# A change to a kernel

A Trainium2 kernel in raw Bass. Each change is traced through the code before it is run; then its result is given, and at the end why.

## The inputs

From the reference program:

~~~python
kernel_name = 'mk_conv_preact_d1_conv_nchw128_r2_94fca1'
~~~

The reference program's inputs, by name, type and shape:

~~~text
x: float32 [4, 64, 128, 128]
L0_conv_w_qkv: float32 [192, 64]
L0_conv_b_qkv: float32 [192]
L0_conv_w_dw: float32 [192, 1, 3, 3]
L0_conv_b_dw: float32 [192]
L0_conv_temperature: float32 [4, 1, 1]
L0_conv_w_mlp: float32 [64, 64]
L0_conv_b_mlp: float32 [64]
L0_conv_w_proj: float32 [64, 64]
L0_conv_b_proj: float32 [64]
~~~

## The kernel

This version passes the check below. Parts that the changes do not touch are left out, as marked.

~~~python
from contextlib import ExitStack
import numpy as np
import concourse.bass as bass
from concourse import mybir
ALU = mybir.AluOpType
ACT = mybir.ActivationFunctionType
F32 = mybir.dt.float32
AX_X = mybir.AxisListType.X
B, C, H, W = 4, 64, 128, 128
HEADS, WS = 4, 8
HW = WS * WS
QKV = 3 * C
P = 2 * C
PAIRS = B // 2
TAPS = 9
EPS = 1e-5
BAND = 2 * WS
BANDS = H // BAND
CHUNKS = PAIRS * BANDS
COLS = W // WS
HALF = C // 2
NW = 4 * COLS
BATCH = 4
BATCHES = COLS // BATCH
STEPS = CHUNKS * BATCHES
PATCH = WS + 2
NPATCH = PATCH * PATCH
EDGES = 9
K = NPATCH + EDGES
FIXED = NPATCH + 3
TOP = FIXED + 3
PIECE = 12
PIECES = QKV // PIECE
WIDE = 2 * BATCH
STAT_ROWS = 512 // W
STATS = H // STAT_ROWS
SPLIT = 16
GATES = 3
LOOKS = (2, 2, 1, 1)
NEG = -3.0e38
TAP_ROWS = 32
PX = 2
TILES = P // TAP_ROWS
BUILDS = HW // (PX * TILES)
def band_of(n):
    return n if n < BANDS else CHUNKS - 1 - n
def rows_used(n):
    return TOP if band_of(n) == 0 else K if band_of(n) == BANDS - 1 else FIXED
def units():
    order = [("mean", 0), ("var", 0)]
    order += [("dw", 0, v) for v in range(3 * HALF // SPLIT)]
    for i in range(STEPS):
        order += fillers(i)
    return {name: at for at, name in enumerate(order)}
def fillers(i):
    n, a = i // BATCHES + 1, i % BATCHES
    if n == CHUNKS:
        return []
    if a < 2:
        fill = [("mix", n, g) for g in range(8 * a, 8 * a + 8)]
    else:
        fill = [("dw", n, v) for v in range(3 * (a - 2), 3 * (a - 2) + 3)]
    if (n, a) == (BANDS - 1, 0):
        fill += [("mean", 1)]
    if (n, a) == (BANDS - 1, 1):
        fill += [("var", 1)]
    return fill
def gates_in(i):
    return (0, 1) if i == 0 else (i + 1, i + 2) if i % 2 and i + 2 < STEPS else ()
def gelus_in(i):
    a = i % BATCHES
    return (0, 1) if i == 0 else (i, i + 1) if a == 2 else gates_in(i) if a == 3 else ()
def looks_until(i):
    return min(i // BATCHES * sum(LOOKS) + sum(LOOKS[:i % BATCHES]), STATS)
def build(nc, x, taps, hot, edges, weights, out):
    with ExitStack() as ctx:
        def sb(name, shape, dt=F32):
            return ctx.enter_context(nc.sbuf_tensor(name, shape, dt))
        def psum(name, shape):
            return ctx.enter_context(nc.psum_tensor(name, shape, F32))
        def sem(name):
            return ctx.enter_context(nc.semaphore(name))
# ... lines 83 to 85 left out
        staged = sb("staged", [P, 2, BAND, W])
        T = sb("T", [P, BAND + 2, W + 2])
        patches = sb("patches", [P, 2, COLS, NPATCH])
        seen = sb("seen", [P, 2, STAT_ROWS, W])
        scores = sb("scores", [P, WIDE, C])
        probs_t = sb("probs_t", [P, WIDE, C])
        v_t = sb("v_t", [P, BATCH * P])
        gate = sb("gate", [P, GATES, 2, BATCH, HW])
        neg_max = sb("neg_max", [P, WIDE])
        total = sb("total", [P, WIDE])
        inv_total = sb("inv_total", [P, WIDE])
        stats = sb("stats", [P, STATS, 6])
        mean_var = sb("mean_var", [P, 2])
# ... lines 99 to 101 left out
        sizes = (P, P, HW, 2 * P, QKV, C, HW, 1)
        consts = sb("consts", [P, sum(sizes)])
        at = [sum(sizes[:n]) for n in range(len(sizes) + 1)]
        ident, group_mean, mlp, proj, w1, other_head, b_mlp, b_proj = (
            consts[:, at[n]:at[n + 1]] for n in range(len(sizes)))
        tap_w = sb("tap_w", [P, 3, QKV])
        hot_b = patches[:].rearrange("p b w k -> p (b w k)")[:, 0:BUILDS * PX * K].rearrange("p (x k) -> p x k", k=K)
        loaded = qkv[:].rearrange("p a k w c -> p (a k w c)").rearrange("p (r w) -> p r w", w=W)
        first = [loaded[:, n * BAND:(n + 1) * BAND] for n in range(6)] + [staged[:, n] for n in range(2)]
        unit_ps = psum("unit_ps", [P, 4, 512])
        rest_ps = psum("rest_ps", [P, 4, 512])
        banks = [unit_ps, rest_ps]
        work = [unit_ps[:, 0:2], unit_ps[:, 2:4]]
        quarter = [half[:, 2 * m:2 * m + 2] for half in banks for m in range(2)]
        pair_ps = rest_ps[:, 0:2]
        turn_ps, proj_ps = pair_ps[:, 0], pair_ps[:, 1]
        score_ps = rest_ps[:, 2:4]
        gate_ps = score_ps[:, :, BATCH * C:]
        x_in = [sem(f"x_in{n}") for n in range(BANDS)]
        x_last = sem("x_last")
        consts_in = sem("consts_in")
        taps_in = sem("taps_in")
        hot_in = sem("hot_in")
        edges_in = sem("edges_in")
# ... lines 126 to 131 left out
        full = [sem("full0"), sem("full1")]
        free = [sem("free0"), sem("free1")]
# ... lines 134 to 141 left out
        centred = sem("centred")
        deviated = sem("deviated")
        seen_done = sem("seen_done")
        patches_ready = sem("patches_ready")
        gate_done = sem("gate_done")
        scores_done = sem("scores_done")
        v_t_done = sem("v_t_done")
        mix_done = sem("mix_done")
        proj_done = sem("proj_done")
        masked = sem("masked")
        max_ready = sem("max_ready")
        shifted = sem("shifted")
        exp_ready = sem("exp_ready")
        total_ready = sem("total_ready")
        inv_ready = sem("inv_ready")
        probs_ready = sem("probs_ready")
        probs_t_ready = sem("probs_t_ready")
        v_t_ready = sem("v_t_ready")
        gate_biased = sem("gate_biased")
        gate_ready = sem("gate_ready")
        table_loaded = sem("table_loaded")
        mixed_ready = sem("mixed_ready")
        out_ready = sem("out_ready")
        number = units()
        halves = x.rearrange("(j b) c h w -> j (b c) h w", j=PAIRS)
        bands = out.rearrange("(j b) c h w -> j (b c) h w", j=PAIRS)
        def wait_full(engine, unit):
            engine.wait_ge(full[number[unit] % 2], number[unit] // 2 + 1)
        def wait_free(engine, unit):
            engine.wait_ge(free[number[unit] % 2], number[unit] // 2 + 1)
        def buffer(unit):
            return number[unit] % 2
        def band_rows(n):
            top = band_of(n) * BAND - 1
            return max(top, 0), min(top + BAND + 2, H), max(-top, 0)
        def evacuate_first(engine, copy, g):
            engine.wait_ge(first_full[g % 4], g // 4 + 1)
            copy(z[0:NPATCH, :, 4 * g:4 * g + 4].rearrange("p c (b t) -> p c b t", t=2),
                 quarter[g % 4][0:NPATCH, :, 0:2 * QKV].rearrange("p t (b c) -> p c b t", b=2)
                 ).then_inc(first_free[g % 4], 1)
        def evacuate_mix(engine, copy, n, g):
            unit = ("mix", n, g)
            wait_full(engine, unit)
            copy(z[0:NPATCH, :, 4 * g:4 * g + 4].rearrange("p c (b t) -> p c b t", t=2),
                 work[buffer(unit)][0:NPATCH, :, 0:2 * QKV].rearrange("p t (b c) -> p c b t", b=2)
                 ).then_inc(free[buffer(unit)], 1)
        def evacuate_dw(engine, copy, n, v):
            unit = ("dw", n, v)
            if n > 1:
                engine.wait_ge(v_t_done, (n - 1) * BATCHES)
            wait_full(engine, unit)
            kind, at = kind_of(v)
            copy(qkv[:, n % 2, kind, :, at:at + SPLIT],
                 work[buffer(unit)][:].rearrange("p a (c w) -> p w (a c)", w=NW)
                 ).then_inc(free[buffer(unit)], 1)
        def kind_of(v):
            return (2, 0, 1)[v // (HALF // SPLIT)], v % (HALF // SPLIT) * SPLIT
        block = ctx.enter_context(nc.Block())
        @block.sync
        def _(sp):
            def load_t(n):
                sp.wait_ge(patches_ready, n)
                lo, hi, to = band_rows(n)
                sp.dma_start(T[:, to:to + hi - lo, 1:1 + W], halves[n // BANDS, :, lo:hi, :]).then_inc(t_in, 16)
            def prefill(n):
                if n < 2:
                    sp.wait_ge(seen_done, 2 * BANDS)
                else:
                    sp.wait_ge(stored[n % 2], (n // 2) * 16)
                rows = slice(band_of(n) * BAND, (band_of(n) + 1) * BAND)
                sp.dma_start(staged[:, n % 2], halves[n // BANDS, :, rows, :]).then_inc(staged_in[n % 2], 16)
            def load_seen(i):
                for p in range(looks_until(i), looks_until(i + 1)):
                    if p >= 2:
                        sp.wait_ge(seen_done, 2 * BANDS + p - 1)
                    rows = slice(p * STAT_ROWS, (p + 1) * STAT_ROWS)
                    sp.dma_start(seen[:, p % 2], halves[1, :, rows, :]).then_inc(seen_in[p % 2], 16)
            def top_rows(which, p):
                wait_full(sp, ("dw", which * BANDS, 5))
                piece = slice(p * PIECE * NW, (p + 1) * PIECE * NW)
                sp.dma_start(z[FIXED:TOP].rearrange("p c w -> p (c w)")[:, piece],
                             edges[EDGES + 3 * which:EDGES + 3 * which + 3, piece]).then_inc(edges_in, 16)
            def store(n):
                sp.wait_ge(out_ready, (n + 1) * BATCHES)
                rows = slice(band_of(n) * BAND, (band_of(n) + 1) * BAND)
                sp.dma_start(bands[n // BANDS, :, rows, :], staged[:, n % 2]).then_inc(stored[n % 2], 16)
            for n in range(BANDS - 1):
                sp.dma_start(first[n], halves[0, :, n * BAND:(n + 1) * BAND, :]).then_inc(x_in[n], 16)
            sp.dma_start(first[-1][:, 0:BAND // 2], halves[0, :, H - BAND:H - BAND // 2, :]).then_inc(x_in[-1], 16)
            sp.dma_start(first[-1][:, BAND // 2:], halves[0, :, H - BAND // 2:, :]).then_inc(x_last, 16)
            sp.wait_ge(x_last, 16)
            sp.dma_start(z[NPATCH:K].rearrange("p c w -> p (c w)"), edges[0:EDGES]).then_inc(edges_in, 16)
# ... lines 234 to 252 left out
            for a in range(BATCHES):
                sp.wait_ge(out_ready, last * BATCHES + a + 1)
                columns = slice(a * BATCH * WS, (a + 1) * BATCH * WS)
                sp.dma_start(bands[PAIRS - 1, :, 0:BAND, columns],
                             staged[:, last % 2, :, columns]).then_inc(stored[last % 2], 16)
            sp.wait_ge(stored[0], 16 * (CHUNKS // 2))
            sp.wait_ge(stored[1], 16 * (CHUNKS // 2 - 1 + BATCHES))
        @block.gpsimd
        def _(pool):
            nc.gpsimd.memset(zeros[:], 0.0).then_inc(zeroed, 1)
        @block.scalar
        def _(act):
            act.dma_start(tap_w[:], taps).then_inc(taps_in, 16)
            act.dma_start(hot_b, hot).then_inc(hot_in, 16)
            act.dma_start(consts[:], weights).then_inc(consts_in, 16)
            def copy(to, of):
                return nc.scalar.activation(to, of, ACT.Copy)
            def evacuate_build(m):
                act.wait_ge(built, m + 1)
                px = PX * TILES
                copy(dw[0:K, :, m * px:(m + 1) * px].rearrange("p c (r x) -> p c r x", x=PX),
                     banks[m % 2][0:K, :, 0:PX * QKV].rearrange("p r (x c) -> p c r x", x=PX)).then_inc(dw_ready, 1)
            def deviation(pair):
                wait_free(act, ("var", pair))
                nc.scalar.activation(small[:, 3:4], small[:, 2:3], ACT.Sqrt).then_inc(deviated, 1)
            def exponent(i):
                act.wait_ge(shifted, i + 1)
                nc.scalar.activation(scores[:], scores[:], ACT.Exp).then_inc(exp_ready, 1)
            def v_up(i):
                act.wait_ge(v_t_done, i + 1)
                if i:
                    act.wait_ge(mix_done, i)
                nc.scalar.activation(v_t[:], turn_ps, ACT.Copy).then_inc(v_t_ready, 1)
            def gelu(j):
                act.wait_ge(gate_biased, j + 1)
                nc.scalar.activation(gate[:, j % GATES], gate[:, j % GATES], ACT.Gelu).then_inc(gate_ready, 1)
            def exp_table(k):
                if k:
                    act.wait_ge(table_loaded, k)
                nc.scalar.activation(small[:, 7:8], zeros[:, 0:1], ACT.Exp).then_inc(table_loaded, 1)
            for m in range(BUILDS):
                evacuate_build(m)
            act.wait_ge(zeroed, 1)
            nc.scalar.activation(small[:, 6:7], zeros[:, 0:1], ACT.Sqrt)
            act.wait_ge(x_in[0], 16)
            act.wait_ge(x_in[1], 16)
            copy(T[:, 1:, 1:1 + W], loaded[:, 0:BAND + 1]).then_inc(first_copied, 1)
            deviation(0)
            exp_table(0)
# ... lines 302 to 306 left out
            for i in range(STEPS):
                n, a = i // BATCHES + 1, i % BATCHES
                more = n < CHUNKS
                if a < 2:
                    if more:
                        evacuate_mix(act, copy, n, 8 * a)
                        evacuate_mix(act, copy, n, 8 * a + 1)
                    exponent(i)
                    v_up(i)
                    if more:
                        for g in range(8 * a + 2, 8 * a + 6):
                            evacuate_mix(act, copy, n, g)
                if a == 2:
                    v_up(i)
                    exponent(i)
                    if more:
                        evacuate_dw(act, copy, n, 0)
                if a == 3:
                    exponent(i)
                    if more:
                        evacuate_dw(act, copy, n, 3)
                    v_up(i)
                if (n, a) == (BANDS - 1, 2):
                    deviation(1)
                now = gelus_in(i)
                for j in now:
                    gelu(j)
                    if more and a == 3 and j == now[0]:
# ... lines 335 to 346 left out
        def _(dve):
            links = [0]
            def copy(to, of):
                return nc.vector.tensor_copy(to, of)
            def link(ins):
                links[0] += 1
                ins.then_inc(chain, 1)
                dve.wait_ge(chain, links[0])
            def aggregate(pair):
                dve.wait_ge(seen_done, 2 * BANDS + pair * STATS)
                nc.vector.bn_aggr(mean_var[:], stats[:].rearrange("p n k -> p (n k)")).then_inc(aggregated, 1)
            def centre(pair):
                unit = ("mean", pair)
                wait_full(dve, unit)
                mean = norm[:, pair, 0:1]
                nc.vector.tensor_copy(mean, work[buffer(unit)][:, 0, 0:1]).then_inc(free[buffer(unit)], 1)
                wait_free(dve, unit)
                link(nc.vector.tensor_tensor(small[:, 0:1], mean_var[:, 0:1], mean, ALU.subtract))
                nc.vector.scalar_tensor_tensor(small[:, 1:2], small[:, 0:1], small[:, 0:1], mean_var[:, 1:2],
                                               op0=ALU.mult, op1=ALU.add).then_inc(centred, 1)
            def variance(pair):
                unit = ("var", pair)
                wait_full(dve, unit)
                nc.vector.tensor_scalar(small[:, 2:3], work[buffer(unit)][:, 0, 0:1], EPS, None,
                                        ALU.add).then_inc(free[buffer(unit)], 1)
            def normaliser(pair):
                dve.wait_ge(deviated, pair + 1)
                link(nc.vector.reciprocal(small[:, 4:5], small[:, 3:4]))
                link(nc.vector.scalar_tensor_tensor(small[:, 5:6], small[:, 4:5], small[:, 4:5], small[:, 2:3],
                                                    op0=ALU.mult, op1=ALU.mult))
                link(nc.vector.tensor_scalar(small[:, 5:6], small[:, 5:6], -0.5, 1.5, ALU.mult, ALU.add))
                link(nc.vector.tensor_tensor(norm[:, pair, 1:2], small[:, 4:5], small[:, 5:6], ALU.mult))
            def pad(edge, pair):
                size = edge.shape[1] * edge.shape[2]
                over = zeros[:, 0:size] if size <= 2 * (BAND + 2) else zeros[:, 0:1].to_broadcast([P, size])
                over = over.rearrange("p (r c) -> p r c", r=edge.shape[1])
                link(nc.vector.tensor_scalar(edge, over, norm[:, pair, 0:1], None, ALU.add))
            def pads(n):
# ... lines 385 to 399 left out
                if n > 1:
                    wait_full(dve, ("mix", n - 1, COLS - 1))
            def normalise(n, b, at=0, size=COLS):
                pair = n // BANDS
                rows = T[:, b * WS:b * WS + PATCH, at * WS:]
                line = rows.ap[1][0]
                windows = bass.AP(rows.tensor, rows.offset, [rows.ap[0], [WS, size], [line, PATCH], [1, PATCH]])
                last = nc.vector.tensor_scalar(patches[:, b, at:at + size].rearrange("p w (r c) -> p w r c", r=PATCH),
                                               windows, norm[:, pair, 0:1], norm[:, pair, 1:2], ALU.subtract, ALU.mult)
                if b == 1:
                    last.then_inc(patches_ready if at + size == COLS else half_ready, 1)
            def look(p):
                dve.wait_ge(seen_in[p % 2], (p // 2 + 1) * 16)
                nc.vector.bn_stats(stats[:, p], seen[:, p % 2]).then_inc(seen_done, 1)
            def mix(i):
                dve.wait_ge(mix_done, i + 1)
                dve.wait_ge(gate_ready, i + 1)
                held = gate[:, i % GATES].rearrange("p b g y -> p b (g y)")
                nc.vector.tensor_tensor(held, pair_ps[:, :, 0:BATCH * HW], held, ALU.mult).then_inc(mixed_ready, 1)
            def scores_up(i):
                dve.wait_ge(scores_done, i + 1)
                if i:
                    dve.wait_ge(probs_t_ready, i)
                over = [P, 2, BATCH, C]
                nc.vector.tensor_tensor(scores[:].rearrange("p (h g) d -> p h g d", h=2),
                                        score_ps[:, :, 0:BATCH * C].rearrange("p h (g d) -> p h g d", d=C),
                                        other_head.unsqueeze(1).unsqueeze(1).to_broadcast(over),
                                        ALU.add).then_inc(masked, 1)
                dve.wait_ge(masked, i + 1)
                nc.vector.tensor_reduce(neg_max[:], scores[:], AX_X, ALU.max, negate=True).then_inc(max_ready, 1)
                dve.wait_ge(max_ready, i + 1)
                nc.vector.tensor_tensor(scores[:], scores[:], neg_max[:].unsqueeze(2).to_broadcast([P, WIDE, C]),
                                        ALU.add).then_inc(shifted, 1)
            def gate_up(j):
                dve.wait_ge(gate_done, j + 1)
                if j >= GATES:
                    dve.wait_ge(proj_done, j - GATES + 1)
                nc.vector.tensor_tensor(
                    gate[:, j % GATES], gate_ps.rearrange("p b (g y) -> p b g y", y=HW),
                    b_mlp.unsqueeze(1).unsqueeze(1).to_broadcast([P, 2, BATCH, HW]), ALU.add).then_inc(gate_biased, 1)
            def divide(i):
                dve.wait_ge(exp_ready, i + 1)
                nc.vector.tensor_reduce(total[:], scores[:], AX_X, ALU.add).then_inc(total_ready, 1)
                dve.wait_ge(total_ready, i + 1)
                nc.vector.reciprocal(inv_total[:], total[:]).then_inc(inv_ready, 1)
                dve.wait_ge(inv_ready, i + 1)
                nc.vector.tensor_tensor(scores[:], scores[:], inv_total[:].unsqueeze(2).to_broadcast([P, WIDE, C]),
                                        ALU.mult).then_inc(probs_ready, 1)
            def turn(i):
                dve.wait_ge(probs_ready, i + 1)
                if i:
                    dve.wait_ge(mix_done, i)
                nc.vector.transpose(probs_t[:].rearrange("p w d -> p (w d)"),
                                    scores[:].rearrange("p w d -> p (w d)")).then_inc(probs_t_ready, 1)
            def residual(i):
                n, a = i // BATCHES, i % BATCHES
                dve.wait_ge(proj_done, i + 1)
                dve.wait_ge(staged_in[n % 2], (n // 2 + 1) * 16)
                to = staged[:, n % 2, :, a * BATCH * WS:(a + 1) * BATCH * WS]
                nc.vector.scalar_tensor_tensor(to, proj_ps.rearrange("p (r c) -> p r c", r=BAND),
                                               b_proj, to, op0=ALU.add, op1=ALU.add).then_inc(out_ready, 1)
            dve.wait_ge(taps_in, 16)
            wide = tap_w
            nc.vector.tensor_tensor(wide[:, 0], wide[:, 0], wide[:, 1], ALU.mult).then_inc(taps_ready, 1)
            dve.wait_ge(taps_ready, 1)
            nc.vector.tensor_tensor(wide[:, 0], wide[:, 0], wide[:, 2], ALU.mult).then_inc(taps_ready, 1)
            for n in range(BANDS):
                dve.wait_ge(x_in[n], 16)
                for r in range(BAND // STAT_ROWS):
                    if n == BANDS - 1 and r == BAND // STAT_ROWS // 2:
                        dve.wait_ge(x_last, 16)
                    last = nc.vector.bn_stats(stats[:, n * (BAND // STAT_ROWS) + r],
                                              first[n][:, r * STAT_ROWS:(r + 1) * STAT_ROWS])
                last.then_inc(seen_done, 2)
            dve.wait_ge(consts_in, 16)
            aggregate(0)
# ... lines 476 to 489 left out
            for i in range(STEPS):
                n, a = i // BATCHES + 1, i % BATCHES
                if i:
                    mix(i - 1)
                if (n, a) == (BANDS - 1, 1):
                    centre(1)
                if (n, a) == (BANDS - 1, 2):
                    variance(1)
                scores_up(i)
                now = gates_in(i)
                if now:
                    gate_up(now[0])
                elif i:
                    residual(i - 1)
                divide(i)
                turn(i)
                if now:
                    if i:
                        residual(i - 1)
                    gate_up(now[1])
                if n < CHUNKS and a == 2:
                    evacuate_dw(dve, copy, n, 1)
                if (n, a) == (BANDS - 1, 2):
                    normaliser(1)
                if a == 2 and n + 1 < CHUNKS:
                    pads(n + 1)
# ... lines 516 to 525 left out
        def _(pe):
            def take(unit):
                if number[unit] > 1:
                    pe.wait_ge(free[buffer(unit)], number[unit] // 2)
                return work[buffer(unit)]
            def build_dw(m):
                if m > 1:
                    pe.wait_ge(dw_ready, m - 1)
                for x in range(PX):
                    for r in range(TILES):
                        rows = slice(r * TAP_ROWS, (r + 1) * TAP_ROWS)
                        last = nc.tensor.matmul(banks[m % 2][0:K, r, x * QKV:(x + 1) * QKV],
                                                hot_b[rows, m * PX + x, :], tap_w[rows, 0], start=True, stop=True)
                last.then_inc(built, 1)
            def idle_products(count):
                for _ in range(count):
                    nc.tensor.matmul(rest_ps[:, 0, 0:QKV], group_mean, w1, start=True, stop=True)
            def group_mean_of(pair):
                unit = ("mean", pair)
                to = take(unit)
                pe.wait_ge(aggregated, pair + 1)
                nc.tensor.matmul(to[:, 0, 0:1], group_mean, mean_var[:, 0:1], start=True,
                                 stop=True).then_inc(full[buffer(unit)], 1)
            def group_var_of(pair):
                unit = ("var", pair)
                to = take(unit)
                pe.wait_ge(centred, pair + 1)
                nc.tensor.matmul(to[:, 0, 0:1], group_mean, small[:, 1:2], start=True,
                                 stop=True).then_inc(full[buffer(unit)], 1)
            def mix_channels(n, g):
                unit = ("mix", n, g)
                to = take(unit)
                if g == 0:
                    pe.wait_ge(patches_ready, n + 1)
                mix_group(to, g).then_inc(full[buffer(unit)], 1)
            def mix_group(to, g):
                for b in range(2):
                    for t in range(2):
                        image = slice(t * C, (t + 1) * C)
                        last = nc.tensor.matmul(
                            to[0:NPATCH, t, b * QKV:(b + 1) * QKV],
                            patches[image, b, g], w1[image],
                            start=True, stop=True)
                return last
            def mix_first(g):
                if g >= 4:
                    pe.wait_ge(first_free[g % 4], g // 4)
                if g == 0:
                    pe.wait_ge(half_ready, 1)
                    wait_free(pe, ("mean", 0))
                    wait_free(pe, ("var", 0))
                if g == COLS // 2:
                    pe.wait_ge(patches_ready, 1)
                mix_group(quarter[g % 4], g).then_inc(first_full[g % 4], 1)
            def depthwise(n, v):
                unit = ("dw", n, v)
                to = take(unit)
                if v == 0 and n == 0:
                    for m in range(4):
                        pe.wait_ge(first_free[m], COLS // 4)
                if v == 0 and n:
                    wait_free(pe, ("mix", n, COLS - 2))
                    wait_free(pe, ("mix", n, COLS - 1))
                if v == 0:
                    pe.wait_ge(edges_in, 16 * (1 + PIECES * sum(n >= m for m in (BANDS - 1, CHUNKS - 1))))
                used = rows_used(n)
                kind, at = kind_of(v)
                for m in range(SPLIT):
                    for h in range(2):
                        c = kind * C + h * HALF + at + m
                        last = nc.tensor.matmul(to[h * HW:(h + 1) * HW, m // 8, m % 8 * NW:(m % 8 + 1) * NW],
                                                dw[0:used, c, :], z[0:used, c, :], start=True, stop=True)
                last.then_inc(full[buffer(unit)], 1)
            def fill(units):
                for unit in units:
                    if unit[0] == "mix":
                        mix_channels(*unit[1:])
                    elif unit[0] == "dw":
                        depthwise(*unit[1:])
                    elif unit[0] == "mean":
                        group_mean_of(unit[1])
                    else:
                        group_var_of(unit[1])
            def qkv_of(n):
                wait_free(pe, ("dw", n, 4))
                wait_free(pe, ("dw", n, 5))
            def windows(i, g):
                at = 4 * (i % BATCHES * BATCH + g)
                return qkv[:, i // BATCHES % 2, :, at:at + 4].rearrange("p k w c -> p k (w c)")
            def side(b, h):
                return slice((h ^ b) * HW, (h ^ b) * HW + HW)
            def score(i):
                if i:
                    pe.wait_ge(masked, i)
                    pe.wait_ge(gate_biased, max(j for m in range(i) for j in gates_in(m)) + 1)
                for g in range(BATCH):
                    q, k = windows(i, g)[:, 0], windows(i, g)[:, 1]
                    for b in range(2):
                        pair = slice(b * C, (b + 1) * C)
                        for h in range(2):
                            rows = slice(h * HW, (h + 1) * HW)
                            last = nc.tensor.matmul(score_ps[pair, h, g * C:(g + 1) * C], q[rows, pair], k[rows, pair],
                                                    start=True, stop=True)
                last.then_inc(scores_done, 1)
            def gates(j, i):
                pe.wait_ge(masked, i + 1)
                if j:
                    pe.wait_ge(gate_biased, j)
                if j // BATCHES > i // BATCHES:
                    wait_free(pe, ("dw", j // BATCHES, 0))
                    wait_free(pe, ("dw", j // BATCHES, 1))
                for g in range(BATCH):
                    for b in range(2):
                        for h in range(2):
                            rows = slice(h * HW, (h + 1) * HW)
                            last = nc.tensor.matmul(gate_ps[side(b, h), b, g * HW:(g + 1) * HW],
                                                    windows(j, g)[rows, 2, b * C:(b + 1) * C], mlp[rows],
                                                    start=True, stop=True)
                last.then_inc(gate_done, 1)
            def turn_v(i):
                if i:
                    pe.wait_ge(mixed_ready, i)
                for g in range(BATCH):
                    last = nc.tensor.transpose(pair_ps[:, 0, g * P:(g + 1) * P], windows(i, g)[:, 2], ident)
                last.then_inc(v_t_done, 1)
            def apply_probs(i):
                pe.wait_ge(v_t_ready, i + 1)
                pe.wait_ge(probs_t_ready, i + 1)
                if i:
                    pe.wait_ge(out_ready, i)
                for g in range(BATCH):
                    for h in range(2):
                        at = slice((2 * g + h) * HW, (2 * g + h + 1) * HW)
                        for b in range(2):
                            rows = slice(b * C, (b + 1) * C)
                            last = nc.tensor.matmul(pair_ps[side(b, h), b, g * HW:(g + 1) * HW],
                                                    probs_t[rows, h * BATCH + g, :], v_t[rows, at],
                                                    start=True, stop=True)
                last.then_inc(mix_done, 1)
            def project(i):
                pe.wait_ge(mixed_ready, i + 1)
                for b in range(2):
                    last = nc.tensor.matmul(proj_ps[:, b * 4 * HW:(b + 1) * 4 * HW], proj[:, b * P:(b + 1) * P],
                                            gate[:, i % GATES, b].rearrange("p g (r c) -> p r g c", c=WS),
                                            start=True, stop=True)
                last.then_inc(proj_done, 1)
            pe.wait_ge(hot_in, 16)
            pe.wait_ge(taps_ready, 2)
            for m in range(BUILDS):
                build_dw(m)
            pe.wait_ge(dw_ready, BUILDS)
            pe.wait_ge(consts_in, 16)
            idle_products(24)
            group_mean_of(0)
            group_var_of(0)
            idle_products(6)
            for g in range(COLS):
                mix_first(g)
            for v in range(6):
                depthwise(0, v)
            for i in range(STEPS):
                units_now = fillers(i)
                now = gates_in(i)
                cut = (2, 4, 6) if i % BATCHES < 2 else (0, 1, 3) if i % BATCHES == 2 else (1, 2, 3)
                if i % BATCHES == 0:
                    qkv_of(i // BATCHES)
                if i == 0:
                    fill(units_now[:cut[0]])
                score(i)
                if i:
                    fill(units_now[:cut[0]])
                if now:
                    gates(now[0], i)
                if i:
                    project(i - 1)
                turn_v(i)
                fill(units_now[cut[0]:cut[1]])
                if now:
                    gates(now[1], i)
                fill(units_now[cut[1]:cut[2]])
                apply_probs(i)
                fill(units_now[cut[2]:])
            project(STEPS - 1)
_ORDER = ("x", "taps", "hot", "edges", "weights")
def _hot():
    hot = np.zeros((TAP_ROWS, HW, K), np.float32)
    for y in range(WS):
        for x in range(WS):
            at = hot[:, y * WS + x]
            for tap in range(TAPS):
                dy, dx = divmod(tap, 3)
                at[tap, (y + dy) * PATCH + x + dx] = 1
                left, right = x == 0 and dx == 0, x == WS - 1 and dx == 2
                top, bottom = y == 0 and dy == 0, y == WS - 1 and dy == 2
                at[TAPS + tap, NPATCH:] = (1, -left, -right, -top, top and left, top and right,
                                           -bottom, bottom and left, bottom and right)
            at[2 * TAPS, NPATCH] = 1
    return hot.reshape(TAP_ROWS, BUILDS, TILES, PX, K).transpose(2, 0, 1, 3, 4).reshape(P, BUILDS * PX * K)
def _edges():
    w = np.arange(NW)
    g, b = w // 4, w // 2 % 2
    left, right, top, bottom = g == 0, g == COLS - 1, b == 0, b == 1
    top_rows = [top, top & left, top & right]
    rows = [w >= 0, left, right, *top_rows, bottom, bottom & left, bottom & right]
    rows += [w < 0] * 3 + top_rows
    return np.repeat(np.stack(rows)[:, None].astype(np.float32), QKV, 1).reshape(EDGES + 6, QKV * NW)
def _other_head():
    head = np.arange(P) % C // (C // HEADS)
    return np.where(head[:, None] == head[None, :C], 0.0, NEG).astype(np.float32)
def kernel(x, L0_conv_w_qkv, L0_conv_b_qkv, L0_conv_w_dw, L0_conv_b_dw, L0_conv_temperature, L0_conv_w_mlp,
# ... lines 736 to 738 left out
    def everywhere(row):
        return np.broadcast_to(row, (P, row.size))
# ... lines 741 to 750 left out
    proj = np.zeros((2, 2, HALF, 2, 2, C), f)
# ... lines 752 to 770 left out
    for name in _ORDER:
        a = np.ascontiguousarray(arrays[name])
        given[f"in_{name}"] = a
        args.append(nc.dram_tensor(f"in_{name}", a.shape, mybir.dt.from_np(a.dtype), kind="ExternalInput").ap())
    args.append(nc.dram_tensor("out_y", (B, C, H, W), F32, kind="ExternalOutput").ap())
# ... lines 776 to 778 left out
~~~

## The check

Each version is built for the chip and then run in the instruction-level simulator with its race detector on. The run must end, and the outputs must be finite and agree with the reference within bounds. A version can fail by a data race, a semaphore race, a deadlock, NaN or inf, wrong values, a read of memory that it has not written, or a refusal by the build. The simulator fills memory that was never written with NaN and refuses most reads of bytes that still belong to an earlier tile.

## Change 1, to the kernel above

~~~diff
--- before.py
+++ after.py
@@ -50,7 +50,11 @@
     order = [("mean", 0), ("var", 0)]
     order += [("dw", 0, v) for v in range(3 * HALF // SPLIT)]
     for i in range(STEPS):
-        order += fillers(i)
+        fill, turns = fillers(i), turns_in(i)
+        if i == 0:
+            order += fill[:2] + turns + fill[2:]
+        else:
+            order += [*fill[:1], *fill[1:2], *turns, *fill[2:]]
     return {name: at for at, name in enumerate(order)}
 def fillers(i):
     n, a = i // BATCHES + 1, i % BATCHES
@@ -65,11 +69,13 @@
     if (n, a) == (BANDS - 1, 1):
         fill += [("var", 1)]
     return fill
+def turns_in(i):
+    return [("turn", j) for j in (i + 2, i)] if i % BATCHES < 2 else []
 def gates_in(i):
-    return (0, 1) if i == 0 else (i + 1, i + 2) if i % 2 and i + 2 < STEPS else ()
+    return [i + 2, i + 3] if i % 2 == 0 and i + 2 < STEPS else []
 def gelus_in(i):
     a = i % BATCHES
-    return (0, 1) if i == 0 else (i, i + 1) if a == 2 else gates_in(i) if a == 3 else ()
+    return (0, 1) if i == 0 else (i, i + 1) if a == 2 else (i + 1, i + 2) if a == 3 and i + 2 < STEPS else ()
 def looks_until(i):
     return min(i // BATCHES * sum(LOOKS) + sum(LOOKS[:i % BATCHES]), STATS)
 def build(nc, x, taps, hot, edges, weights, out):
@@ -89,7 +95,7 @@
         seen = sb("seen", [P, 2, STAT_ROWS, W])
         scores = sb("scores", [P, WIDE, C])
         probs_t = sb("probs_t", [P, WIDE, C])
-        v_t = sb("v_t", [P, BATCH * P])
+        v_t = sb("v_t", [P, 2, BATCH * P])
         gate = sb("gate", [P, GATES, 2, BATCH, HW])
         neg_max = sb("neg_max", [P, WIDE])
         total = sb("total", [P, WIDE])
@@ -105,6 +111,8 @@
         ident, group_mean, mlp, proj, w1, other_head, b_mlp, b_proj = (
             consts[:, at[n]:at[n + 1]] for n in range(len(sizes)))
         tap_w = sb("tap_w", [P, 3, QKV])
+        late_v_t = tap_w[:].rearrange("p k c -> p (k c)")[:, 0:BATCH * P]
+        v_ts = [v_t[:, 0], v_t[:, 0], v_t[:, 1], late_v_t]
         hot_b = patches[:].rearrange("p b w k -> p (b w k)")[:, 0:BUILDS * PX * K].rearrange("p (x k) -> p x k", k=K)
         loaded = qkv[:].rearrange("p a k w c -> p (a k w c)").rearrange("p (r w) -> p r w", w=W)
         first = [loaded[:, n * BAND:(n + 1) * BAND] for n in range(6)] + [staged[:, n] for n in range(2)]
@@ -114,9 +122,9 @@
         work = [unit_ps[:, 0:2], unit_ps[:, 2:4]]
         quarter = [half[:, 2 * m:2 * m + 2] for half in banks for m in range(2)]
         pair_ps = rest_ps[:, 0:2]
-        turn_ps, proj_ps = pair_ps[:, 0], pair_ps[:, 1]
+        mix_ps, proj_ps = pair_ps[:, :, 0:BATCH * HW], pair_ps[:, :, BATCH * HW:]
         score_ps = rest_ps[:, 2:4]
-        gate_ps = score_ps[:, :, BATCH * C:]
+        gate_ps = [proj_ps, score_ps[:, :, BATCH * C:]]
         x_in = [sem(f"x_in{n}") for n in range(BANDS)]
         x_last = sem("x_last")
         consts_in = sem("consts_in")
@@ -145,7 +153,7 @@
         patches_ready = sem("patches_ready")
         gate_done = sem("gate_done")
         scores_done = sem("scores_done")
-        v_t_done = sem("v_t_done")
+        half_done = sem("half_done")
         mix_done = sem("mix_done")
         proj_done = sem("proj_done")
         masked = sem("masked")
@@ -156,7 +164,6 @@
         inv_ready = sem("inv_ready")
         probs_ready = sem("probs_ready")
         probs_t_ready = sem("probs_t_ready")
-        v_t_ready = sem("v_t_ready")
         gate_biased = sem("gate_biased")
         gate_ready = sem("gate_ready")
         table_loaded = sem("table_loaded")
@@ -188,12 +195,20 @@
         def evacuate_dw(engine, copy, n, v):
             unit = ("dw", n, v)
             if n > 1:
-                engine.wait_ge(v_t_done, (n - 1) * BATCHES)
+                wait_full(engine, ("turn", (n - 1) * BATCHES - 3))
             wait_full(engine, unit)
             kind, at = kind_of(v)
             copy(qkv[:, n % 2, kind, :, at:at + SPLIT],
                  work[buffer(unit)][:].rearrange("p a (c w) -> p w (a c)", w=NW)
                  ).then_inc(free[buffer(unit)], 1)
+        def v_up(engine, copy, i):
+            unit = ("turn", i)
+            used = i if i % BATCHES == 1 else i - 2 if i % BATCHES == 0 else i - 3
+            if used > 0:
+                engine.wait_ge(mix_done, used)
+            wait_full(engine, unit)
+            copy(v_ts[i % BATCHES].rearrange("p (h x) -> p h x", h=2),
+                 work[buffer(unit)][:, :, 0:BATCH * HW]).then_inc(free[buffer(unit)], 1)
         def kind_of(v):
             return (2, 0, 1)[v // (HALF // SPLIT)], v % (HALF // SPLIT) * SPLIT
         block = ctx.enter_context(nc.Block())
@@ -278,11 +293,6 @@
             def exponent(i):
                 act.wait_ge(shifted, i + 1)
                 nc.scalar.activation(scores[:], scores[:], ACT.Exp).then_inc(exp_ready, 1)
-            def v_up(i):
-                act.wait_ge(v_t_done, i + 1)
-                if i:
-                    act.wait_ge(mix_done, i)
-                nc.scalar.activation(v_t[:], turn_ps, ACT.Copy).then_inc(v_t_ready, 1)
             def gelu(j):
                 act.wait_ge(gate_biased, j + 1)
                 nc.scalar.activation(gate[:, j % GATES], gate[:, j % GATES], ACT.Gelu).then_inc(gate_ready, 1)
@@ -312,12 +322,11 @@
                         evacuate_mix(act, copy, n, 8 * a)
                         evacuate_mix(act, copy, n, 8 * a + 1)
                     exponent(i)
-                    v_up(i)
+                    v_up(act, copy, i)
                     if more:
                         for g in range(8 * a + 2, 8 * a + 6):
                             evacuate_mix(act, copy, n, g)
                 if a == 2:
-                    v_up(i)
                     exponent(i)
                     if more:
                         evacuate_dw(act, copy, n, 0)
@@ -325,7 +334,6 @@
                     exponent(i)
                     if more:
                         evacuate_dw(act, copy, n, 3)
-                    v_up(i)
                 if (n, a) == (BANDS - 1, 2):
                     deviation(1)
                 now = gelus_in(i)
@@ -415,7 +423,7 @@
                 dve.wait_ge(mix_done, i + 1)
                 dve.wait_ge(gate_ready, i + 1)
                 held = gate[:, i % GATES].rearrange("p b g y -> p b (g y)")
-                nc.vector.tensor_tensor(held, pair_ps[:, :, 0:BATCH * HW], held, ALU.mult).then_inc(mixed_ready, 1)
+                nc.vector.tensor_tensor(held, mix_ps, held, ALU.mult).then_inc(mixed_ready, 1)
             def scores_up(i):
                 dve.wait_ge(scores_done, i + 1)
                 if i:
@@ -435,7 +443,7 @@
                 if j >= GATES:
                     dve.wait_ge(proj_done, j - GATES + 1)
                 nc.vector.tensor_tensor(
-                    gate[:, j % GATES], gate_ps.rearrange("p b (g y) -> p b g y", y=HW),
+                    gate[:, j % GATES], gate_ps[j % 2].rearrange("p b (g y) -> p b g y", y=HW),
                     b_mlp.unsqueeze(1).unsqueeze(1).to_broadcast([P, 2, BATCH, HW]), ALU.add).then_inc(gate_biased, 1)
             def divide(i):
                 dve.wait_ge(exp_ready, i + 1)
@@ -455,8 +463,8 @@
                 n, a = i // BATCHES, i % BATCHES
                 dve.wait_ge(proj_done, i + 1)
                 dve.wait_ge(staged_in[n % 2], (n // 2 + 1) * 16)
-                to = staged[:, n % 2, :, a * BATCH * WS:(a + 1) * BATCH * WS]
-                nc.vector.scalar_tensor_tensor(to, proj_ps.rearrange("p (r c) -> p r c", r=BAND),
+                to = staged[:, n % 2, :, a * BATCH * WS:(a + 1) * BATCH * WS].rearrange("p (b r) c -> p b r c", b=2)
+                nc.vector.scalar_tensor_tensor(to, proj_ps.rearrange("p b (r c) -> p b r c", r=WS),
                                                b_proj, to, op0=ALU.add, op1=ALU.add).then_inc(out_ready, 1)
             dve.wait_ge(taps_in, 16)
             wide = tap_w
@@ -495,18 +503,20 @@
                     centre(1)
                 if (n, a) == (BANDS - 1, 2):
                     variance(1)
+                now = gates_in(i - 1) if i else [0, 1]
+                if now and a == 1:
+                    gate_up(now[0])
                 scores_up(i)
-                now = gates_in(i)
+                if now and a != 1:
+                    gate_up(now[0])
+                for unit in turns_in(i)[:1]:
+                    v_up(dve, copy, unit[1])
                 if now:
-                    gate_up(now[0])
-                elif i:
+                    gate_up(now[1])
+                if i:
                     residual(i - 1)
                 divide(i)
                 turn(i)
-                if now:
-                    if i:
-                        residual(i - 1)
-                    gate_up(now[1])
                 if n < CHUNKS and a == 2:
                     evacuate_dw(dve, copy, n, 1)
                 if (n, a) == (BANDS - 1, 2):
@@ -602,6 +612,8 @@
                         mix_channels(*unit[1:])
                     elif unit[0] == "dw":
                         depthwise(*unit[1:])
+                    elif unit[0] == "turn":
+                        turn_v(unit[1])
                     elif unit[0] == "mean":
                         group_mean_of(unit[1])
                     else:
@@ -617,20 +629,22 @@
             def score(i):
                 if i:
                     pe.wait_ge(masked, i)
-                    pe.wait_ge(gate_biased, max(j for m in range(i) for j in gates_in(m)) + 1)
                 for g in range(BATCH):
                     q, k = windows(i, g)[:, 0], windows(i, g)[:, 1]
                     for b in range(2):
                         pair = slice(b * C, (b + 1) * C)
                         for h in range(2):
                             rows = slice(h * HW, (h + 1) * HW)
-                            last = nc.tensor.matmul(score_ps[pair, h, g * C:(g + 1) * C], q[rows, pair], k[rows, pair],
+                            last = nc.tensor.matmul(score_ps[pair, h ^ b, g * C:(g + 1) * C], q[rows, pair], k[rows, pair],
                                                     start=True, stop=True)
                 last.then_inc(scores_done, 1)
             def gates(j, i):
-                pe.wait_ge(masked, i + 1)
-                if j:
-                    pe.wait_ge(gate_biased, j)
+                if j > 1:
+                    pe.wait_ge(gate_biased, j - 1)
+                if j % 2 == 0 and i:
+                    pe.wait_ge(out_ready, i)
+                if j % 2 and j > 1:
+                    pe.wait_ge(masked, i + 1)
                 if j // BATCHES > i // BATCHES:
                     wait_free(pe, ("dw", j // BATCHES, 0))
                     wait_free(pe, ("dw", j // BATCHES, 1))
@@ -638,37 +652,59 @@
                     for b in range(2):
                         for h in range(2):
                             rows = slice(h * HW, (h + 1) * HW)
-                            last = nc.tensor.matmul(gate_ps[side(b, h), b, g * HW:(g + 1) * HW],
+                            last = nc.tensor.matmul(gate_ps[j % 2][side(b, h), b, g * HW:(g + 1) * HW],
                                                     windows(j, g)[rows, 2, b * C:(b + 1) * C], mlp[rows],
                                                     start=True, stop=True)
                 last.then_inc(gate_done, 1)
             def turn_v(i):
-                if i:
-                    pe.wait_ge(mixed_ready, i)
+                unit = ("turn", i)
+                to = take(unit)
                 for g in range(BATCH):
-                    last = nc.tensor.transpose(pair_ps[:, 0, g * P:(g + 1) * P], windows(i, g)[:, 2], ident)
-                last.then_inc(v_t_done, 1)
+                    for h in range(2):
+                        rows = slice(h * HW, (h + 1) * HW)
+                        last = nc.tensor.transpose(to[:, h, g * HW:(g + 1) * HW], windows(i, g)[rows, 2],
+                                                   ident[rows, rows])
+                last.then_inc(full[buffer(unit)], 1)
             def apply_probs(i):
-                pe.wait_ge(v_t_ready, i + 1)
+                wait_free(pe, ("turn", i))
                 pe.wait_ge(probs_t_ready, i + 1)
                 if i:
                     pe.wait_ge(out_ready, i)
+                for j in gates_in(i)[:1]:
+                    pe.wait_ge(gate_done, j + 1)
                 for g in range(BATCH):
                     for h in range(2):
-                        at = slice((2 * g + h) * HW, (2 * g + h + 1) * HW)
+                        at = slice((h * BATCH + g) * HW, (h * BATCH + g + 1) * HW)
                         for b in range(2):
                             rows = slice(b * C, (b + 1) * C)
-                            last = nc.tensor.matmul(pair_ps[side(b, h), b, g * HW:(g + 1) * HW],
-                                                    probs_t[rows, h * BATCH + g, :], v_t[rows, at],
+                            last = nc.tensor.matmul(mix_ps[side(b, h), b, g * HW:(g + 1) * HW],
+                                                    probs_t[rows, (h ^ b) * BATCH + g, :], v_ts[i % BATCHES][rows, at],
                                                     start=True, stop=True)
                 last.then_inc(mix_done, 1)
+            def gated(i, rows, b):
+                return gate[rows, i % GATES, b].rearrange("p g (r c) -> p r g c", c=WS)
+            def wait_gated(i):
+                pe.wait_ge(mixed_ready, i + 1)
+                for j in gates_in(i)[:1]:
+                    pe.wait_ge(gate_biased, j + 1)
             def project(i):
-                pe.wait_ge(mixed_ready, i + 1)
+                wait_gated(i)
                 for b in range(2):
-                    last = nc.tensor.matmul(proj_ps[:, b * 4 * HW:(b + 1) * 4 * HW], proj[:, b * P:(b + 1) * P],
-                                            gate[:, i % GATES, b].rearrange("p g (r c) -> p r g c", c=WS),
-                                            start=True, stop=True)
+                    for t in range(2):
+                        last = nc.tensor.matmul(proj_ps[t * C:(t + 1) * C, b],
+                                                proj[:, b * P + t * C:b * P + (t + 1) * C], gated(i, slice(0, P), b),
+                                                start=True, stop=True)
                 last.then_inc(proj_done, 1)
+            def project_half(i, second):
+                if second:
+                    pe.wait_ge(half_done, i // 4 * 2 + (i % 4 == 0) + 1)
+                else:
+                    wait_gated(i)
+                for b in range(2):
+                    rows = slice((b ^ second) * HW, (b ^ second) * HW + HW)
+                    last = nc.tensor.matmul(proj_ps[:, b], proj[rows, b * P:(b + 1) * P], gated(i, rows, b),
+                                            start=not second, stop=bool(second))
+                last.then_inc(proj_done if second else half_done, 1)
             pe.wait_ge(hot_in, 16)
             pe.wait_ge(taps_ready, 2)
             for m in range(BUILDS):
@@ -684,27 +720,39 @@
             for v in range(6):
                 depthwise(0, v)
             for i in range(STEPS):
-                units_now = fillers(i)
-                now = gates_in(i)
-                cut = (2, 4, 6) if i % BATCHES < 2 else (0, 1, 3) if i % BATCHES == 2 else (1, 2, 3)
-                if i % BATCHES == 0:
+                a, units_now, turns = i % BATCHES, fillers(i), turns_in(i)
+                if a == 0:
                     qkv_of(i // BATCHES)
                 if i == 0:
-                    fill(units_now[:cut[0]])
+                    fill(units_now[:2])
+                    gates(0, 0)
+                    gates(1, 0)
                 score(i)
-                if i:
-                    fill(units_now[:cut[0]])
-                if now:
-                    gates(now[0], i)
-                if i:
+                if not units_now:
                     project(i - 1)
-                turn_v(i)
-                fill(units_now[cut[0]:cut[1]])
-                if now:
-                    gates(now[1], i)
-                fill(units_now[cut[1]:cut[2]])
+                    fill(turns)
+                elif a < 2:
+                    if i:
+                        fill(units_now[:1])
+                        project_half(i - 1, 0)
+                        fill(units_now[1:2])
+                    fill(turns[:1])
+                    if i:
+                        project_half(i - 1, 1)
+                    fill(turns[1:])
+                    fill(units_now[2:6])
+                elif a == 2:
+                    project(i - 1)
+                    fill(units_now)
+                else:
+                    fill(units_now[:1])
+                    project(i - 1)
+                    fill(units_now[1:])
+                for j in gates_in(i):
+                    gates(j, i)
                 apply_probs(i)
-                fill(units_now[cut[2]:])
+                if a < 2:
+                    fill(units_now[6:])
             project(STEPS - 1)
 _ORDER = ("x", "taps", "hot", "edges", "weights")
 def _hot():
~~~

### Trace

1. Hunks in order.
- `units()`: numbers two "turn" units after the first two fillers of each step with a < 2.
- `turns_in`, `gates_in`, `gelus_in`: turn(i+2) and turn(i) when a < 2; gates (i+2, i+3) on even i.
- `v_t` becomes [P, 2, 512]; `late_v_t` aliases `tap_w`; `v_ts` picks by i % 4.
- PSUM: `mix_ps` is columns 0:256 and `proj_ps` columns 256:512 of rest banks 0 and 1; `gate_ps` alternates between `proj_ps` and the upper half of the score banks.
- Semaphores: `v_t_done` and `v_t_ready` go, `half_done` comes.
- `evacuate_dw` waits on a turn unit; `v_up` is shared by ACT and DVE.
- ACT drops `v_up` for a = 2, 3. DVE moves both `gate_up` calls and gains `v_up(i+2)`. `residual` uses a (b r) view.
- PE: score bank h ^ b, new gate waits, turn through `work`, `project` in column halves, `project_half` in row halves, new step loop.

2. Do the unit numbers match PE order? At i = 0, `units()` gives fill[:2], turn 2, turn 0, fill[2:]. PE runs `fill(units_now[:2])`, `fill(turns[:1])`, `fill(turns[1:])`, `fill(units_now[2:6])`, `fill(units_now[6:])`. At i = 1 it is mix 8, mix 9, turn 3, turn 1, then the rest, in both. For a = 2 and 3 there are no turns and fillers stay in order. In the last chunk only turns exist. The numbering agrees.

3. Are the v_t buffers reused safely? `used` is i for a = 1 (slot 0, last read by apply i-1, so mix_done >= i), i-2 for a = 0 (last reader i-3), and i-3 for a = 2 or 3 (last reader i-4). Each wait covers its reader. `late_v_t` takes 512 of the 576 columns of `tap_w`, whose printed last readers are the `build_dw` matmuls. DVE first writes it in v_up(3), behind `wait_full(engine, unit)` for a later PE instruction, and matmuls complete in program order. Lines 476 to 489 are left out and are not judged.

4. Is the new transpose legal? Input is `windows(i, g)[rows, 2]`, [64, 128], with `ident[rows, rows]`, [64, 64]; output `to[:, h, g * HW:(g + 1) * HW]` is [128, 64]. Row tile h writes bank h, so the two row tiles never share a bank. The Trainium skill's PSUM page warns of exactly that collision. `v_up` copies [128, 2, 256] into a (h x) view of 512 columns, and `apply_probs` reads at (h * BATCH + g) * HW, the same layout.

5. Does h ^ b carry through? Score partitions of half b and channel half h land in bank h ^ b, so scores index w = (h ^ b) * BATCH + g. `apply_probs` reads `probs_t[rows, (h ^ b) * BATCH + g, :]`, which agrees. Its output side(b, h), bank b is unchanged. Bank h ^ b does receive two row tiles, but in different partition halves, hence different quadrants.

6. Step i = 0. PE: gates(0, 0) into rest banks 0 and 1, gates(1, 0) into the score banks' upper columns, score(0). DVE: scores_up(0) gives masked 1, gate_up(0) and gate_up(1) give gate_biased 2. ACT frees mix 0, mix 1 and turn 0, and DVE frees turn 2. Then gates(2, 0) waits gate_biased 1, and gates(3, 0) waits gate_biased 2 and masked 1. apply_probs(0) waits turn 0 free, probs_t_ready 1 and gate_done 3. All are reachable, so mix_done becomes 1. The removed gate_biased wait in `score` matters for score(1) against gate_up(1)'s read; probs_t_ready 1 comes after gate_up(1) on DVE, whose queue is in order, and apply_probs(0) already took it, with a separate semaphore behind each DVE result.

7. Step i = 1, PE. score(1) waits masked 1. Then mix 8, and `project_half(0, 0)`: wait_gated(0) needs mixed_ready 1 and gate_biased 3. DVE at i = 1 runs mix(0) (gate_ready 1 comes from gelu(0) on ACT), then gate_up(2) since a == 1, giving both. The half product increments `half_done` to 1. Next mix 9 and turn 3, then `project_half(0, 1)`.

8. What does the second half wait for? `pe.wait_ge(half_done, i // 4 * 2 + (i % 4 == 0) + 1)` with argument i = 0: 0 * 2 + 1 + 1 = 2. How many increments exist by then? `half_done` rises only in `last.then_inc(proj_done if second else half_done, 1)` when second is 0, and the calls have arguments 0, 3, 4, 7, 8 and so on. The ordinal counts are 1, 2, 3, 4, 5. The formula gives 2, 1, 4, 3, 6. Argument 0 asks for 2 while the value is 1.

9. Can anything else supply it? The next increment is project_half(3, 0), issued by the same PE stream at i = 4, behind this wait. `half_done` is a new name, and no other added line increments it. PE therefore blocks for good. DVE then stops in gate_up(3): j >= GATES needs proj_done 1, which only the second half of project 0 gives. ACT stalls behind PE, and sync never sees out_ready 1.

10. Remaining places. Accumulation across halves uses start on the first and none on the second; the halves use opposite row tiles in each bank, so the intended wait is the right kind, with a wrong count. For argument 3 the count 1 would be too low, but that is never reached. `residual` pairs [P, 2, 8, 32] with the same shape of `proj_ps`. `v_t` grows by 2 KiB per partition; the total cannot be formed from the printed lines.

11. Weighing. The wait for half_done 2 at i = 1 has a single increment before it on its own engine, so it fails on every schedule. No printed line of step 0 races or is refused. The too-low count at argument 3 lies beyond the stop. The forecast is a hang on PE at the second half of project 0.

Verdict before the run: it deadlocks (chance of passing: 3 in 100).

### Result

The version deadlocked.

~~~text
DeadlockException: Deadlock detected!
simulate(): machine quiescent with 53 timeline(s) still parked — deadlock:
  core 0 I-12617: parked on SemWait { wait: SyncWait { sync_type: semaphore, id: 96, ant_name: Some("barrier_Pool_Activation_PE_DVE_SP_gather"), wait_mode: sem_ge_imm, wait_value: Some(4), wait_reg: None }, receive_overhead_ns: 8 }
  core 0 I-1606: parked on SemWait { wait: SyncWait { sync_type: semaphore, id: 148, ant_name: Some("proj_done"), wait_mode: sem_ge_imm, wait_value: Some(1), wait_reg: None }, receive_overhead_ns: 7 }
  core 0 I-379: parked on SemWait { wait: SyncWait { sync_type: semaphore, id: 123, ant_name: Some("full1"), wait_mode: sem_ge_imm, wait_value: Some(11), wait_reg: None }, receive_overhead_ns: 8 }
[cut]
~~~

## Trying a fix

Steps 8 and 9 found it. In the message, `proj_done` at 1 is `gate_up(3)`; `full1` at 11 is unit 21, `("turn", 1)`, in ACT's `v_up(1)`. PE's `half_done` wait is absent from the printed part, which is cut. The bonus belongs to arguments with i % 4 == 3.

~~~diff
--- before.py
+++ after.py
@@ -698,5 +698,5 @@
             def project_half(i, second):
                 if second:
-                    pe.wait_ge(half_done, i // 4 * 2 + (i % 4 == 0) + 1)
+                    pe.wait_ge(half_done, i // 4 * 2 + (i % 4 == 3) + 1)
                 else:
                     wait_gated(i)
~~~

Arguments 0, 3, 4, 7, 8 now ask for 1, 2, 3, 4, 5, exactly the increments issued by then, through argument 56. Each second half follows its own first half, so the opposite row tiles are ordered and `proj_done` can rise. No memory is added. The remaining risk is a fault in later steps that the stop hid: the `gate_ps` handovers, the three `v_t` slots, or omitted lines. The printed waits for these recount correctly. Chance of passing: 86 in 100.

The patched version passed the check.

The pass confirms that the arithmetic of the `half_done` wait was the whole fault in the simulator; the patched version was not run on a chip. The patch cures it: argument 0 no longer waits for its own successor, and arguments 3 and 7 no longer pass on a count reached before their own first half. It gives up no part of the change and adds no wait. The printed lines show no other place to mend.

## Why change 1 failed

The rule comes from the code: an engine's wait can end only if increments that do not lie behind that same wait reach its value. `half_done` rises on PE alone, so a value above the first halves already issued cannot arrive. Before the change `project` finished in one pass behind `mixed_ready`, with no wait of PE on its own later work. A chip would hang too, because nothing else increments `half_done`; the Trainium skill's hang page names unsatisfiable semaphore waits as a usual cause.

The trace in hindsight. The forecast was right. Step 8 decided it by setting the counts asked against those supplied, and step 9 showed that no other increment exists. Step 10's second fault, "For argument 3 the count 1 would be too low", is true of the failing version and absent from the patched version, which asks for 2. The pass of the patched version shows that in the simulator the buffer reuse of step 3, the transposes of step 4 and the dropped `gate_biased` wait of step 6 raise no objection. Step 3 left the unprinted lines unjudged.

To carry over. When a semaphore's wait value is computed from a loop index and only some trips increment it, list the real call arguments, count the increments ahead of each wait, and compare every value with the formula.
